# A change to a kernel

A Trainium2 kernel in raw Bass. Each change is traced through the code before it is run; then its result is given, and at the end why.

## The inputs

From the reference program:

~~~python
kernel_name = 'mk_flamingo_gated_d4_seqx_r4_c07a69'
~~~

The reference program's inputs, by name, type and shape:

~~~text
x: float32 [32, 112, 256]
ctx_1024: float32 [32, 375, 256]
mask_BxS2_bk0: bool [32, 375]
mask_BxSxS2_fk0: float32 [32, 112, 375]
mask_BxS2_bf1: bool [32, 375]
mask_BxSxS2_ik1: int32 [32, 112, 375]
g_xattn: float32 [4]
g_ffn: float32 [4]
L0_xattn_Wq: float32 [256, 256]
L0_xattn_bq: float32 [256]
L0_xattn_Wk: float32 [256, 256]
L0_xattn_bk: float32 [256]
L0_xattn_Wo: float32 [256, 256]
L0_xattn_bo: float32 [256]
L0_ffn_Wr: float32 [256, 8]
L0_ffn_norm_w: float32 [8, 256]
L0_ffn_Wg: float32 [8, 256, 512]
L0_ffn_Wu: float32 [8, 256, 512]
L0_ffn_Wd: float32 [8, 512, 256]
L0_ffn_f_norm: float32 [256]
L0_ffn_fWg: float32 [256, 128]
L0_ffn_fWu: float32 [256, 128]
L0_ffn_fWd: float32 [128, 256]
L1_ffn_ew: float32 [6, 3]
L1_ffn_act_w: float32 [6]
L1_ffn_We: float32 [20, 256, 256]
L1_ffn_be: float32 [20, 256]
L1_ffn_Wq: float32 [6, 256, 256]
L1_ffn_Wk: float32 [6, 256, 256]
L1_ffn_Wv: float32 [6, 256, 256]
L1_ffn_Wo: float32 [6, 256, 256]
L1_ffn_ln_g: float32 [256]
L1_ffn_ln_b: float32 [256]
L2_xattn_Wq: float32 [256, 256]
L2_xattn_bq: float32 [256]
L2_xattn_Wk: float32 [256, 256]
L2_xattn_bk: float32 [256]
L2_xattn_Wv: float32 [256, 256]
L2_xattn_bv: float32 [256]
L2_xattn_Wo: float32 [256, 256]
L2_xattn_bo: float32 [256]
L2_ffn_ternary_weight: int32 [256, 256]
L2_ffn_bias: float32 [256]
L2_ffn_act_scale: float32 []
L3_xattn_gamma: float32 [256]
L3_xattn_beta: float32 [256]
L3_ffn_router_w: float32 [8, 256]
L3_ffn_router_b: float32 [8]
L3_ffn_expert_weights: float32 [8, 256, 256]
~~~

## The kernel

This version passes the check below. Parts that the changes do not touch are left out, as marked.

~~~python
import concourse.bass as bass
from concourse import mybir
from itertools import count as counter
F32 = mybir.dt.float32
U32 = mybir.dt.uint32
I32 = mybir.dt.int32
U8 = mybir.dt.uint8
ALU = mybir.AluOpType
ACT = mybir.ActivationFunctionType
AX = mybir.AxisListType
B, S, D, L = 32, 112, 256, 375
P = 128
DC = D // P
KC = 3
KR = L // KC
# ... lines 16 to 25 left out
def sb(nc, name, shape, dtype):
    return nc.alloc_sbuf_tensor(f"{name}_{next(SERIAL)}", shape, dtype)
# ... lines 28 to 43 left out
def opening_storage(k, o):
    nc = k.nc
    o.wq = sb(nc, "l0_wq", [P, DC, D], F32)
    o.wk = sb(nc, "l0_wk", [P, DC, D], F32)
    o.bq = sb(nc, "l0_bq", [P, DC], F32)
    o.bk = sb(nc, "l0_bk", [P, DC], F32)
    o.bqk = sb(nc, "l0_bqk", [P, DC], F32)
    o.bo = sb(nc, "l0_bo", [S, D], F32)
    names = ("gates_loaded tanh_done zeroed consts_ready zeros_ready weights_loaded columns_loaded product_ready columns_ready bias_product "
             "a_copied gbo_done columns_copied")
    o.s = {n: sem(nc, n) for n in names.split()}
    o.PRODUCT, o.COLUMNS, o.BIAS = 6, 4, 5
def opening_loads(k, w, o, sp):
# ... lines 57 to 64 left out
    for t, src in ((o.wq, k.inputs["L0_xattn_Wq"]), (o.wk, k.inputs["L0_xattn_Wk"])):
# ... lines 66 to 79 left out
def opening_constants(k, w, o, s, pool):
    pool.memset(k.ident[:, :], 0.0)
    pool.memset(k.tri[:, :], 1.0).then_inc(o.s["zeroed"], 1)
    pool.memset(k.ones[:, :], 1.0)
# ... lines 84 to 92 left out
    pool.wait_ge(s["mean_done"], 4)
    pool.tensor_scalar(w.var_eps[:, 0:4], w.mean_var[:, 0:4, 1], LN_EPS, None, ALU.add).then_inc(s["eps_added"], 1)
    pool.wait_ge(s["eps_added"], 1)
    pool.tensor_tensor(w.rstd[:, 0:4], w.var_eps[:, 0:4], k.neg_half[0:S, 0:4], ALU.pow).then_inc(s["rstd_done"], 1)
def opening_gates(k, o, act):
    act.dma_start(k.gates[:, 0:4], row(k.inputs["g_xattn"]).partition_broadcast(P)).then_inc(o.s["gates_loaded"], 16)
    act.dma_start(k.gates[:, 4:8], row(k.inputs["g_ffn"]).partition_broadcast(P)).then_inc(o.s["gates_loaded"], 16)
    act.dma_start(o.bq[:, :], (k.inputs["L0_xattn_bq"])).then_inc(o.s["columns_loaded"], 16)
    act.dma_start(o.bk[:, :], (k.inputs["L0_xattn_bk"])).then_inc(o.s["columns_loaded"], 16)
    act.dma_start(o.bo[:, :], row(k.inputs["L0_xattn_bo"]).partition_broadcast(S)).then_inc(o.s["columns_loaded"], 16)
    for j in range(2):
# ... lines 104 to 110 stand in the diff
        dve.wait_ge(k.x_loaded[j // 2], 16)
        dve.bn_stats(w.stats[:, j, :], batch(k.x_sb, j)).then_inc(s["stats_done"], 1)
        dve.wait_ge(s["stats_done"], j + 1)
        dve.bn_aggr(w.mean_var[:, j, :], w.stats[:, j, :]).then_inc(s["mean_done"], 1)
    dve.wait_ge(o.s["columns_loaded"], 48)
    dve.tensor_tensor(o.bqk[:, :], o.bq[:, :], o.bk[:, :], ALU.mult).then_inc(o.s["bias_product"], 1)
    dve.wait_ge(s["rstd_done"], 1)
    for j in range(2):
        norm(j)
    dve.wait_ge(o.s["product_ready"], 1)
# ... lines 121 to 130 stand in the diff
def opening_products(k, o, pe):
    pe.wait_ge(o.s["consts_ready"], 1)
    pe.wait_ge(o.s["weights_loaded"], 32)
    for a in range(DC):
        cut = slice(a * P, (a + 1) * P)
        for c in range(DC):
            mm = pe.matmul(k.ps[:, o.PRODUCT + a, 0:D], o.wq[:, c, cut], o.wk[:, c, :], start=c == 0, stop=c == DC - 1)
    mm.then_inc(o.s["product_ready"], 1)
    pe.wait_ge(o.s["columns_loaded"], 48)
    for a in range(DC):
# ... lines 141 to 151 stand in the diff
    CT, XR, AHEAD, LAG = 4, 4, 10, 3
    with nc.cleanup_on_exit():
        w = Fields()
        w.pad = sb(nc, "pad", [S, B * L], U8)
# ... lines 156 to 162 stand in the diff
        w.wo_loaded = sem(nc, "wo_loaded")
        w.ctx_t_loaded = [sem(nc, f"ctx_t{j}_loaded") for j in range(CT)]
        stats = w.stats = sb(nc, "stats", [S, B, 6], F32)
        mean_var = w.mean_var = sb(nc, "mean_var", [S, B, 2], F32)
        var_eps = w.var_eps = sb(nc, "var_eps", [S, B], F32)
        rstd = w.rstd = sb(nc, "rstd", [S, B], F32)
        xn = w.xn = sb(nc, "xn", [S, XR, D], F32)
        xn_t = sb(nc, "xn_t", [P, 2, DC, S], F32)
        q_t = sb(nc, "q_t", [P, 2, DC, S], F32)
        qbk = sb(nc, "qbk", [S, B], F32)
        mask_f = sb(nc, "mask_f", [S, 2, L], F32)
        add = sb(nc, "add", [S, 2, L], F32)
        probs = sb(nc, "probs", [S, LAG, L], F32)
        neg_top = sb(nc, "neg_top", [S, LAG], F32)
        row_sum = sb(nc, "row_sum", [S, B], F32)
        gain = sb(nc, "gain", [S, B], F32)
# ... lines 179 to 196 stand in the diff
                opening_loads(k, w, o, sp)
                sp.wait_ge(o.s["zeros_ready"], 1)
                for j in range(CT, B):
                    sp.wait_ge(s["scores_done"], j - CT + 1)
# ... lines 201 to 216 left out
            def _(pool):
                def norm_scale(g):
                    cut = slice(g * GROUP, (g + 1) * GROUP)
                    pool.wait_ge(s["mean_done"], (g + 1) * GROUP)
                    pool.tensor_scalar(var_eps[:, cut], mean_var[:, cut, 1], LN_EPS, None, ALU.add).then_inc(s["eps_added"], 1)
                    pool.wait_ge(s["eps_added"], g + 1)
                    pool.tensor_tensor(rstd[:, cut], var_eps[:, cut], k.neg_half[0:S, 0:GROUP], ALU.pow).then_inc(s["rstd_done"], 1)
                def copy_mask(j):
                    if j == 0:
                        pool.wait_ge(k.pad_loaded, 16)
                    if j == 4:
                        pool.wait_ge(k.pad_rest_loaded, 16)
                    pool.tensor_copy(mask_f[:, j % 2, :], w.pad[:, j * L:(j + 1) * L]).then_inc(s["mask_copied"], 1)
# ... lines 230 to 236 stand in the diff
                def add_bias(j):
                    x = batch(k.x_sb, j)
                    if j == 0:
                        pool.wait_ge(o.s["gbo_done"], 1)
                    pool.wait_ge(s["normed"], j + 1)
                    pool.tensor_tensor(x, x, w.gbo[:, :], ALU.add).then_inc(s["bias_added"], 1)
# ... lines 243 to 279 left out
            def _(dve):
                def statistics(j):
# ... lines 282 to 285 left out
                    dve.bn_stats(stats[:, j, :], batch(k.x_sb, j)).then_inc(s["stats_done"], 1)
                    dve.wait_ge(s["stats_done"], j + 1)
                    dve.bn_aggr(mean_var[:, j, :], stats[:, j, :]).then_inc(s["mean_done"], 1)
                def norm(j):
                    dve.wait_ge(s["rstd_done"], j // GROUP + 1)
                    dve.wait_ge(s["mean_done"], j + 1)
# ... lines 292 to 300 stand in the diff
                    dve.wait_ge(s["masks_done"], j + 1)
                    if j >= LAG:
                        dve.wait_ge(s["probs_transposed"], j - LAG + 1)
                    dve.tensor_tensor_reduce(out=probs[:, v, :], in0=k.ps[0:S, SCORE + u, 0:L], in1=add[:, u, :], scale=1.0, scalar=BIG,
                                             op0=ALU.add, op1=ALU.min, accum_out=neg_top[:, v:v + 1]).then_inc(s["logits_done"], 1)
# ... lines 306 to 311 left out
                def residual(j):
                    x = batch(k.x_sb, j)
                    dve.wait_ge(s["gain_done"], j + 1)
                    dve.wait_ge(s["bias_added"], j + 1)
                    dve.wait_ge(s["out_done"], j + 1)
                    dve.scalar_tensor_tensor(x, k.ps[0:S, OUT + j % 2, 0:D], gain[:, j:j + 1], x, ALU.mult, ALU.add).then_inc(s["residual_done"], 1)
                def out_statistics(j):
                    dve.wait_ge(s["residual_done"], j + 1)
                    dve.bn_stats(m.stats[:, j, :], batch(k.x_sb, j)).then_inc(m.s["stats_done"], 1)
# ... lines 321 to 331 stand in the diff
                    if 0 <= j - LAG - 1 < B:
                        residual(j - LAG - 1)
                    if 0 <= j - 9 and (j - 9) % HB == 0 and (j - 9) // HB < 7:
                        for x in range(j - 9, j - 9 + HB):
                            token_norm(k, m, t, dve, x)
# ... lines 337 to 341 left out
                        dve.wait_ge(s["att_copied"], G * g + 18)
                        token_rows(k, m, t, dve, g, PLACES)
                    if j < B:
                        mask_scores(j)
                    if 0 <= j - LAG + 1 < B:
# ... lines 347 to 352 stand in the diff
                        out_statistics(j - LAG - 1)
                        out_mean(j - LAG - 1)
                    if 0 <= g and j == G * g + 18:
                        token_pick(k, m, t, dve, g)
                    if 0 <= g < 2 and j == G * g + 21:
# ... lines 358 to 372 left out
            def _(act):
                def copy_xn(j):
                    u = j % 2
                    act.wait_ge(s["xn_transposed"], j + 1)
                    if j >= 2:
                        act.wait_ge(s["q_done"], j - 1)
                    act.activation(xn_t[:, u, :, :], k.ps[:, XNT, 0:DC * S].rearrange("p (c q) -> p c q", c=DC), ACT.Copy).then_inc(s["xn_t_copied"], 1)
                def copy_q(j):
                    u = j % 2
                    act.wait_ge(s["q_done"], j + 1)
                    if j == 0:
                        act.wait_ge(o.s["columns_copied"], 1)
                    if j >= 2:
                        act.wait_ge(s["scores_done"], j - 1)
                    for a in range(DC):
                        ins = act.activation(q_t[:, u, a, :], k.ps[:, Q, a * S:(a + 1) * S], ACT.Identity, bias=w.c0[:, a:a + 1])
                    ins.then_inc(s["q_copied"], 1)
                def exp(j):
                    v = j % LAG
                    act.wait_ge(s["logits_done"], j + 1)
                    act.activation(probs[:, v, :], probs[:, v, :], ACT.Exp, bias=neg_top[:, v:v + 1], scale=-1.0,
                                   accum_out=row_sum[:, j:j + 1]).then_inc(s["probs_done"], 1)
# ... lines 395 to 406 left out
                def copy_xt(b):
                    act.wait_ge(t.s["transposed"], b + 1)
                    act.wait_ge(s["xn_transposed"], min(b + TOKENS + 3, B))
# ... lines 410 to 418 left out
                for j in range(B + LAG):
# ... lines 420 to 437 left out
                    if j == 20:
                        act.wait_ge(m.s["shared_loaded"], 80)
                        for c in range(DC):
                            act.activation(m.fwu[:, c, :], m.fwu[:, c, :], ACT.Copy, scale=m.f_norm[:, c:c + 1])
            @block.tensor
            def _(pe):
                def transpose_xn(j):
                    pe.wait_ge(s["normed"], j + 1)
                    if j:
                        pe.wait_ge(s["xn_t_copied"], j)
                    for c in range(DC):
                        mm = pe.transpose(k.ps[:, XNT, c * S:(c + 1) * S], xn[:, j % XR, c * P:(c + 1) * P], k.ident[0:S, 0:S])
                    mm.then_inc(s["xn_transposed"], 1)
                def project_q(j):
                    u = j % 2
# ... lines 453 to 467 stand in the diff
                    pe.wait_ge(s["q_copied"], j + 1)
                    pe.wait_ge(w.ctx_t_loaded[j % CT], 16 * (j // CT + 1))
                    if j >= 2:
                        pe.wait_ge(s["logits_done"], j - 1)
# ... lines 472 to 482 left out
                def transpose_token(b):
                    pe.wait_ge(t.s["normed"], b + 1)
                    pe.wait_ge(s["xn_t_copied"], min(b + TOKENS + 2, B))
# ... lines 486 to 558 left out
def routed_statistics(k, r, dve, j):
    dve.bn_stats(r.stats[:, j, :], batch(k.x_sb, j)).then_inc(r.stats_done, 1)
    if j % NB:
        dve.wait_ge(r.stats_done, j)
        dve.bn_aggr(r.mean_var[:, j - 1, :], r.stats[:, j - 1, :]).then_inc(r.mean_done, 1)
def last_routed_mean(k, r, dve, j):
    dve.wait_ge(r.stats_done, j + 1)
    dve.bn_aggr(r.mean_var[:, j, :], r.stats[:, j, :]).then_inc(r.mean_done, 1)
def routed_scales(k, r, pool, h):
    cut = slice(NB * h, NB * (h + 1))
    pool.wait_ge(r.mean_done, NB * (h + 1))
    pool.tensor_scalar(r.var_eps[:, cut], r.mean_var[:, cut, 1], LN_EPS, None, ALU.add).then_inc(r.eps_added, 1)
    pool.wait_ge(r.eps_added, h + 1)
    pool.tensor_tensor(r.rstd[:, cut], r.var_eps[:, cut], k.neg_half[0:S, 0:NB], ALU.pow).then_inc(r.rstd_done, 1)
def first_routed_shifts(k, r, pool):
    cut = slice(0, NB)
    pool.tensor_scalar(r.neg_mean[:, cut], r.mean_var[:, cut, 0], -1.0, None, ALU.mult).then_inc(r.means_negated, 1)
    pool.wait_ge(r.means_negated, 1)
    pool.wait_ge(r.rstd_done, 1)
    pool.tensor_tensor(r.shift[:, cut], r.neg_mean[:, cut], r.rstd[:, cut], ALU.mult).then_inc(r.shifts_done, 1)
def first_routed_norm(k, r, act, j):
    act.wait_ge(r.shifts_done, 1)
    act.activation(r.xn[:, j, :], batch(k.x_sb, j), ACT.Identity, bias=r.shift[:, j:j + 1], scale=r.rstd[:, j:j + 1]).then_inc(r.normed, 1)
def routed_transpose(k, r, pe, j):
    pe.wait_ge(r.normed, j + 1)
    if j >= 2:
        pe.wait_ge(r.xt_copied, j - 1)
    for a in range(DC):
        mm = pe.transpose(k.ps[:, R_XT + j % 2, a * S:(a + 1) * S], r.xn[:, j % NB, a * P:(a + 1) * P], k.ident[0:S, 0:S])
    mm.then_inc(r.transposed, 1)
def routed_copy(k, r, act, j):
    act.wait_ge(r.transposed, j + 1)
    act.activation(r.xn_t[:, j, :, :], k.ps[:, R_XT + j % 2, 0:DC * S].rearrange("p (a t) -> p a t", a=DC), ACT.Copy).then_inc(r.xt_copied, 1)
def routed_logits(k, r, pe, j, at):
# ... lines 593 to 595 left out
    for c in range(DC):
        mm = pe.matmul(k.ps[0:S, R_LOGITS, at:at + E3], r.xn_t[:, j, c, :], r.rw_t[:, c, :], start=c == 0, stop=c == DC - 1)
    mm.then_inc(r.logits_done, 1)
def routed_storage(k, r):
# ... lines 600 to 611 left out
    r.xn = sb(nc, "xn", [S, NB, D], F32)
    r.xn_t = sb(nc, "xn_t", [P, B, DC, S], F32)
    r.means_negated = sem(nc, "means_negated")
    r.shifts_done = sem(nc, "shifts_done")
    r.normed = sem(nc, "normed")
# ... lines 617 to 619 left out
    r.stats_done = sem(nc, "stats_done")
    r.mean_done = sem(nc, "mean_done")
    r.eps_added = sem(nc, "eps_added")
    r.rstd_done = sem(nc, "rstd_done")
# ... lines 624 to 627 left out
MASKED_CT, MASKED_MR = 4, 3
def masked_storage(k, e):
# ... lines 630 to 641 left out
    names = "stats_done mean_done eps_added rstd_done"
# ... lines 643 to 648 left out
def masked_scale(k, e, pool, g):
    cut = slice(4 * g, 4 * (g + 1))
    pool.wait_ge(e.s["mean_done"], 4 * (g + 1))
    pool.tensor_scalar(e.var_eps[:, cut], e.mean_var[:, cut, 1], LN_EPS, None, ALU.add).then_inc(e.s["eps_added"], 1)
    pool.wait_ge(e.s["eps_added"], g + 1)
    pool.tensor_tensor(e.rstd[:, cut], e.var_eps[:, cut], k.neg_half[0:S, 0:4], ALU.pow).then_inc(e.s["rstd_done"], 1)
def masked_statistics(k, e, dve, j):
    dve.bn_stats(e.stats[:, j, :], batch(k.x_sb, j)).then_inc(e.s["stats_done"], 1)
    dve.wait_ge(e.s["stats_done"], j + 1)
    dve.bn_aggr(e.mean_var[:, j, :], e.stats[:, j, :]).then_inc(e.s["mean_done"], 1)
def masked_attention(k, r, e):
    nc = k.nc
    layer = 3
    SCALE = D ** -0.5
    MASKED = 9e15
    CT, MR, LAG, XR, AHEAD = MASKED_CT, MASKED_MR, 3, 4, 10
    with nc.cleanup_on_exit():
        xn = sb(nc, "xn", [S, XR, D], F32)
        xn_t = sb(nc, "xn_t", [P, 2, DC, S], F32)
        size = sb(nc, "size", [S, 2, L], F32)
        masked = sb(nc, "masked", [S, 1], F32)
        add = sb(nc, "add", [S, 2, L], F32)
# ... lines 671 to 681 left out
        XNT, SCORE, PT, OUT = 0, 2, 4, 6
        GROUP = 4
        names = ("rows_scaled normed xn_transposed xn_t_copied scores_done masked_ready sized add_done "
# ... lines 685 to 688 left out
        with nc.Block() as block:
# ... lines 690 to 703 left out
            def _(pool):
                def add_beta(j):
# ... lines 706 to 708 left out
                    pool.wait_ge(s["normed"], j + 1)
# ... lines 710 to 736 left out
            def _(dve):
                def norm(j):
                    dve.wait_ge(e.s["rstd_done"], j // GROUP + 1)
                    dve.wait_ge(e.s["mean_done"], j + 1)
                    if j >= XR:
                        dve.wait_ge(s["xn_transposed"], j - XR + 1)
                    dve.tensor_scalar(xn[:, j % XR, :], batch(k.x_sb, j), e.mean_var[:, j, 0:1], e.rstd[:, j:j + 1], ALU.subtract, ALU.mult).then_inc(s["normed"], 1)
                def mask_scores(j):
# ... lines 745 to 753 left out
                    dve.tensor_tensor_reduce(out=probs[:, v, :], in0=kept[:, u, :], in1=add[:, u, :], scale=1.0, scalar=BIG,
                                             op0=ALU.add, op1=ALU.min, accum_out=neg_top[:, v:v + 1]).then_inc(s["logits_done"], 1)
# ... lines 756 to 782 left out
                for j in range(B + LAG + 1):
# ... lines 784 to 789 left out
                    if j + XR < B:
                        norm(j + XR)
# ... lines 792 to 800 left out
            def _(act):
                def add_mask(j):
# ... lines 803 to 808 left out
                    act.activation(add[:, u, :], size[:, u, :], ACT.Relu, bias=masked[:, :], scale=-MASKED).then_inc(s["add_done"], 1)
                def copy_xn(j):
                    u = j % 2
                    act.wait_ge(s["xn_transposed"], j + 1)
                    if j >= 2:
                        act.wait_ge(s["scores_done"], j - 1)
                    act.activation(xn_t[:, u, :, :], k.ps[:, XNT + u, 0:DC * S].rearrange("p (c q) -> p c q", c=DC), ACT.Copy,
                                   scale=-SCALE).then_inc(s["xn_t_copied"], 1)
                def exp(j):
                    v = j % LAG
                    act.wait_ge(s["logits_done"], j + 1)
                    act.activation(probs[:, v, :], probs[:, v, :], ACT.Exp, bias=neg_top[:, v:v + 1], scale=-1.0,
                                   accum_out=row_sum[:, j:j + 1]).then_inc(s["probs_done"], 1)
# ... lines 822 to 860 left out
            def _(pe):
                def transpose_xn(j):
                    u = j % 2
                    pe.wait_ge(s["normed"], j + 1)
                    if j >= 2:
                        pe.wait_ge(s["xn_t_copied"], j - 1)
                    for c in range(DC):
                        mm = pe.transpose(k.ps[:, XNT + u, c * S:(c + 1) * S], xn[:, j % XR, c * P:(c + 1) * P], k.ident[0:S, 0:S])
                    mm.then_inc(s["xn_transposed"], 1)
                def scores(j):
                    u = j % 2
                    pe.wait_ge(s["xn_t_copied"], j + 1)
# ... lines 873 to 875 left out
                    for c in range(DC):
                        mm = pe.matmul(k.ps[0:S, SCORE + u, 0:L], xn_t[:, u, c, :], ctx_t[:, j % CT, c, :], start=c == 0, stop=c == DC - 1)
# ... lines 878 to 897 left out
                for j in range(B + LAG):
# ... lines 899 to 902 left out
                    if j == B + 1:
                        pe.wait_ge(s["xn_t_copied"], B)
# ... lines 905 to 934 left out
def searched_storage(k, net):
    nc = k.nc
    net.wq, net.wqh, net.wkh, net.wv, net.wo = (sb(nc, name, [P, NODES, DC, D], F32) for name in ("wq", "wqh", "wkh", "wv", "wo"))
# ... lines 938 to 946 left out
    names = "stats_done mean_done eps_added rstd_done scalars_loaded rows_loaded be_scaled rows_scaled ends_scaled"
# ... lines 948 to 950 left out
    def load_raw(sp, n):
        c, i = divmod(n, 5)
        t, src = ((net.wq, k.inputs["L1_ffn_We"][edges[c][0][0]]), (net.wqh, k.inputs["L1_ffn_Wq"][c]), (net.wkh, k.inputs["L1_ffn_Wk"][c]),
# ... lines 954 to 968 left out
def mixture_weights(k, w):
# ... lines 970 to 989 left out
    names = ("shared_loaded norms_loaded iota_ready stats_done mean_done vars_scaled xr_scales_done sizes_done vars_shifted "
             "token_rstd_done r_invs_done")
    w.s = {n: sem(nc, n) for n in names.split()}
def token_half_scales(k, w, pool, n):
    cut = slice(n * HB, (n + 1) * HB)
    pool.wait_ge(w.s["mean_done"], (n + 1) * HB)
# ... lines 996 to 999 left out
    cut = slice(g * G, (g + 1) * G)
# ... lines 1001 to 1006 left out
    cut = slice(g * G, (g + 1) * G)
# ... lines 1008 to 1011 left out
def routing_storage(k, w, net):
    nc = k.nc
    t = Fields()
    homes = (net.wq, net.wqh, net.wkh, net.wv)
# ... lines 1016 to 1054 left out
    names = ("normed transposed xt_copied logits_done logits_taken logits_read exps_done routes_done places_done places_read dve_step put_ready self_added")
# ... lines 1056 to 1063 left out
def each(col, width):
    return col.unsqueeze(2).broadcast_to([S, G, width])
def token_norm(k, w, t, dve, x):
    g, j = divmod(x, G)
    dve.wait_ge(w.s["xr_scales_done"], x // HB + 1)
    dve.tensor_scalar(t.xr[g][:, j, :], k.x_sb[:, x, :], w.mean_var[:, x, 0:1], w.xr_scale[:, x:x + 1], ALU.subtract, ALU.mult).then_inc(t.s["normed"], 1)
def token_shift(k, w, t, dve, g, at):
    cut = slice(g * G, (g + 1) * G)
# ... lines 1072 to 1080 left out
def token_pick(k, w, t, dve, g):
# ... lines 1082 to 1092 left out
    for r in range(TOP_K):
        ins = dve.tensor_tensor(t.route[:, r, :, :], w.iota[:, :].unsqueeze(1).broadcast_to([S, G, E]), each(t.best_f[:, :, r], E), ALU.is_equal)
# ... lines 1095 to 1098 left out
def token_places(k, w, t, pe, g, at):
# ... lines 1100 to 1103 left out
    pe.matmul(at.rearrange("p (g e) -> p g e", g=G), k.ones[0:S, 0:S], w.counts[:, :].unsqueeze(1).broadcast_to([S, G, E]), start=False, stop=False)
    for j in range(G - 1):
        mm = pe.matmul(at[:, (j + 1) * E:G * E].rearrange("p (g e) -> p g e", e=E), k.ones[0:S, 0:S],
                       t.routes[:, j, :].unsqueeze(1).broadcast_to([S, G - 1 - j, E]), start=False, stop=j == G - 2)
    mm.then_inc(t.s["places_done"], 1)
def token_rows(k, w, t, dve, g, at):
# ... lines 1110 to 1112 left out
    ins = dve.scalar_tensor_tensor(t.place, place_ps, float(CAPACITY - 1), w.base[:, :].unsqueeze(1).broadcast_to([S, G, E]), ALU.min, ALU.add)
# ... lines 1114 to 1129 left out
    cut = slice(g * G, (g + 1) * G)
# ... lines 1131 to 1147 left out
def route_tokens(k, w, net, t):
# ... lines 1149 to 1151 left out
    with nc.cleanup_on_exit():
# ... lines 1153 to 1160 left out
        with nc.Block() as block:
# ... lines 1162 to 1237 left out
            def _(pe):
                def transpose(q):
# ... lines 1240 to 1242 left out
                    for i in range(HB):
                        pe.wait_ge(t.s["normed"], G * LAST + h * HB + i + 1)
# ... lines 1245 to 1290 left out
def run_experts(k, w, net):
# ... lines 1292 to 1294 left out
    with nc.cleanup_on_exit():
# ... lines 1296 to 1305 left out
        with nc.Block() as block:
# ... lines 1307 to 1326 left out
            def _(pool):
# ... lines 1328 to 1339 left out
                for c in range(NODES):
                    pool.wait_ge(net.raw_loaded[c], 80)
                    pool.tensor_scalar(net.wq[:, c, :, :], net.wq[:, c, :, :], net.ew[:, 3 * c:3 * c + 1], None, ALU.mult).then_inc(net.s["ends_scaled"], 1)
# ... lines 1343 to 1347 left out
            def _(act):
                def copy_rows(u):
# ... lines 1350 to 1354 left out
                    for c in range(DC):
                        ins = act.activation(rows_t[:, u % 2, c, :], k.ps[:, RT + c, :], ACT.Copy, scale=w.norm[:, u // UNITS_E, c:c + 1])
# ... lines 1357 to 1426 left out
def gathered_attention(k, w, net):
    nc = k.nc
    SCALE = D ** -0.5
    STEEP = 1e7
    CT, MR, LAG, XR, FR = 4, 3, 3, 4, 5
# ... lines 1432 to 1437 left out
    with nc.cleanup_on_exit():
# ... lines 1439 to 1447 left out
        xn = sb(nc, "xn", [S, XR, D], F32)
        xn_t = sb(nc, "xn_t", [P, 2, DC, S], F32)
        keep = sb(nc, "keep", [S, 2, L], F32)
        add = sb(nc, "add", [S, 2, L], F32)
# ... lines 1452 to 1458 left out
        XNT, SCORE, PT, OUT, PRODUCT, BIAS = 0, 1, 3, 4, 6, 7
# ... lines 1460 to 1462 left out
        names = ("ones_ready added stats_done mean_done eps_added rstd_done normed xn_transposed xn_t_copied scores_done keep_done add_done "
# ... lines 1464 to 1471 left out
        with nc.Block() as block:
# ... lines 1473 to 1503 left out
            def _(pool):
# ... lines 1505 to 1510 left out
                def norm_scale(g):
                    j0, j1 = GROUPS[g]
                    cut = slice(j0, j1)
                    pool.wait_ge(s["mean_done"], j1)
                    pool.tensor_scalar(var_eps[:, cut], mean_var[:, cut, 1], LN_EPS, None, ALU.add).then_inc(s["eps_added"], 1)
                    pool.wait_ge(s["eps_added"], g + 1)
                    pool.tensor_tensor(rstd[:, cut], var_eps[:, cut], k.neg_half[0:S, 0:j1 - j0], ALU.pow).then_inc(s["rstd_done"], 1)
# ... lines 1518 to 1527 left out
                pool.wait_ge(net.s["mean_done"], NB)
                pool.tensor_scalar(w.var_eps[:, 0:NB], net.mean_var[:, :, 1], LN_EPS, None, ALU.add).then_inc(net.s["eps_added"], 1)
                pool.wait_ge(net.s["eps_added"], 1)
                pool.tensor_tensor(net.rstd[:, :], w.var_eps[:, 0:NB], k.neg_half[0:S, 0:NB], ALU.pow).then_inc(net.s["rstd_done"], 1)
                pool.wait_ge(net.s["rstd_done"], 1)
            @block.vector
            def _(dve):
# ... lines 1535 to 1541 left out
                def statistics(j):
                    dve.wait_ge(s["added"], TOP_K * (j + 1))
                    dve.bn_stats(stats[:, j, :], batch(k.x_sb, j)).then_inc(s["stats_done"], 1)
                    dve.wait_ge(s["stats_done"], j + 1)
                    dve.bn_aggr(mean_var[:, j, :], stats[:, j, :]).then_inc(s["mean_done"], 1)
                def norm(j):
                    dve.wait_ge(s["rstd_done"], group_of[j] + 1)
                    dve.wait_ge(s["mean_done"], j + 1)
                    if j >= XR:
                        dve.wait_ge(s["xn_transposed"], j - XR + 1)
                    dve.tensor_scalar(xn[:, j % XR, :], batch(k.x_sb, j), mean_var[:, j, 0:1], rstd[:, j:j + 1], ALU.subtract, ALU.mult).then_inc(s["normed"], 1)
                def mask_scores(j):
# ... lines 1554 to 1563 left out
                    dve.tensor_tensor_reduce(out=probs[:, v, :], in0=kept[:, u, :], in1=add[:, u, :], scale=1.0, scalar=BIG,
                                             op0=ALU.add, op1=ALU.min, accum_out=neg_top[:, v:v + 1]).then_inc(s["logits_done"], 1)
# ... lines 1566 to 1576 left out
                def next_statistics(j):
                    dve.wait_ge(s["residual_done"], j + 1)
                    dve.bn_stats(w.stats[:, j, :], batch(k.x_sb, j)).then_inc(net.s["stats_done"], 1)
                    dve.wait_ge(net.s["stats_done"], j + 1)
                    dve.bn_aggr(net.mean_var[:, j, :], w.stats[:, j, :]).then_inc(net.s["mean_done"], 1)
                def copy_biases():
                    dve.wait_ge(s["products_done"], PRODUCTS)
                    biases = k.ps[:, BIAS, 0:OUT_BIAS].rearrange("p (c i a) -> p c i a", i=3, a=DC)
# ... lines 1585 to 1622 left out
            def _(act):
                def add_mask(j):
# ... lines 1625 to 1628 left out
                    act.activation(add[:, u, :], mask_in[:, j // 2 % MR, u, :], ACT.Relu, bias=minus_one[:, :], scale=-1.0).then_inc(s["add_done"], 1)
                def keep_mask(j):
# ... lines 1631 to 1634 left out
                    act.activation(keep[:, u, :], add[:, u, :], ACT.Relu, bias=one[:, :], scale=-STEEP).then_inc(s["keep_done"], 1)
                def copy_xn(j):
                    u = j % 2
                    act.wait_ge(s["xn_transposed"], j + 1)
                    if j >= 2:
                        act.wait_ge(s["scores_done"], j - 1)
                    act.activation(xn_t[:, u, :, :], k.ps[:, XNT, 0:DC * S].rearrange("p (c q) -> p c q", c=DC), ACT.Copy,
                                   scale=-SCALE).then_inc(s["xn_t_copied"], 1)
                def exp(j):
                    v = j % LAG
                    act.wait_ge(s["logits_done"], j + 1)
                    act.activation(probs[:, v, :], probs[:, v, :], ACT.Exp, bias=neg_top[:, v:v + 1], scale=-1.0,
                                   accum_out=row_sum[:, j:j + 1]).then_inc(s["probs_done"], 1)
                def copy_probs_t(j):
# ... lines 1649 to 1652 left out
                    act.activation(probs_t[:, u, :, :], k.ps[0:KR, PT, 0:KC * S].rearrange("p (c q) -> p c q", c=KC), ACT.Copy,
                                   scale=k.tg[0:KR, 1:2]).then_inc(s["probs_t_copied"], 1)
                def copy_product(q):
                    c, i = divmod(q, 3)
                    act.wait_ge(s["products_done"], q + 1)
                    act.activation((net.wqh, net.wkh, net.wv)[i][:, c, :, :], k.ps[:, product_bank(q), :].rearrange("p (a d) -> p a d", a=DC), ACT.Copy,
                                   scale=net.ew[:, q:q + 1]).then_inc(s["products_copied"], 1)
# ... lines 1660 to 1679 left out
            def _(pe):
                def transpose_xn(j):
                    pe.wait_ge(s["normed"], j + 1)
                    if j >= 1:
                        pe.wait_ge(s["xn_t_copied"], j)
                    for c in range(DC):
                        mm = pe.transpose(k.ps[:, XNT, c * S:(c + 1) * S], xn[:, j % XR, c * P:(c + 1) * P], k.ident[0:S, 0:S])
                    mm.then_inc(s["xn_transposed"], 1)
                def scores(j):
                    u = j % 2
                    pe.wait_ge(s["xn_t_copied"], j + 1)
# ... lines 1691 to 1778 left out
    m.bq, m.bk, m.bv = (k.ctx_sb[:, 7, 0, 2 * i:2 * i + DC] for i in range(3))
# ... lines 1780 to 1785 left out
def searched_network(k, w, m):
    nc = k.nc
    edges = searched_edges()
    with nc.cleanup_on_exit():
# ... lines 1790 to 1797 left out
        xn = sb(nc, "xn", [S, PAIR, D], F32)
# ... lines 1799 to 1810 left out
        EVEN, ODD, SCORE, PT = 0, 1, 2, 6
# ... lines 1812 to 1836 left out
        with nc.Block() as block:
# ... lines 1838 to 1847 left out
            def _(pool):
# ... lines 1849 to 1856 left out
                pool.tensor_copy(m.bv_wide, m.bv.unsqueeze(2).broadcast_to([P, DC, S])).then_inc(m.s["bv_spread"], 1)
# ... lines 1858 to 1903 left out
            def _(dve):
                dve.wait_ge(w.s["mean_done"], NB)
                dve.wait_ge(w.s["rstd_done"], 1)
                for j in range(NB):
                    dve.tensor_scalar(first_input(j // PAIR)[:, j % PAIR, :], batch(k.x_sb, j), w.mean_var[:, j, 0:1], w.rstd[:, j:j + 1],
                                      ALU.subtract, ALU.mult).then_inc(s["normed"], 1)
# ... lines 1910 to 1914 left out
                def subtract_top(m):
# ... lines 1916 to 1923 left out
                    dve.tensor_tensor(probs[:, m % 2, :, :, :], scores,
                                      top[:, :, :].unsqueeze(3).broadcast_to([S, 4, PAIR * HQ, S]), ALU.subtract).then_inc(s["diff_done"], 1)
# ... lines 1926 to 1986 left out
            def _(act):
# ... lines 1988 to 2027 left out
                def exp(m):
                    act.wait_ge(s["diff_done"], m + 1)
                    act.activation(probs[:, m % 2, :, :, :], probs[:, m % 2, :, :, :], ACT.Exp, scale=HD ** -0.5).then_inc(s["probs_done"], 1)
# ... lines 2031 to 2049 left out
            def _(pe):
                def transpose_input(g):
                    if g < STREAMS:
                        pe.wait_ge(s["normed"], PAIR * (g + 1))
# ... lines 2054 to 2181 left out
    f.scale = sb(nc, "scale", [P, 1], F32)
# ... lines 2183 to 2192 left out
def ternary_scales(k, f, pool, g):
    p0, p1 = TERNARY_GROUPS[g]
    cut = slice(2 * p0, 2 * p1)
    pool.wait_ge(f.s["mean_done"], 2 * p1)
    pool.tensor_scalar(f.var_eps[:, cut], f.mean_var[:, cut, 1], LN_EPS, None, ALU.add).then_inc(f.s["eps_added"], 1)
    pool.wait_ge(f.s["eps_added"], g + 1)
    pool.tensor_tensor(f.rstd[:, cut], f.var_eps[:, cut], k.neg_half[0:S, 0:2 * (p1 - p0)], ALU.pow).then_inc(f.s["rstd_done"], 1)
    pool.wait_ge(f.s["rstd_done"], g + 1)
# ... lines 2201 to 2207 left out
def ternary_statistics(k, f, dve, j):
    dve.bn_stats(f.stats[:, j, :], k.x_sb[:, j, :]).then_inc(f.s["stats_done"], 1)
    dve.wait_ge(f.s["stats_done"], j + 1)
    dve.bn_aggr(f.mean_var[:, j, :], f.stats[:, j, :]).then_inc(f.s["mean_done"], 1)
def many_headed_attention(k, w, f):
    nc = k.nc
    with nc.cleanup_on_exit():
# ... lines 2215 to 2221 left out
        xn = sb(nc, "xn", [S, 2, D], F32)
        xn_t = sb(nc, "xn_t", [P, DC, S], F32)
# ... lines 2224 to 2226 left out
        add = sb(nc, "add", [S, 2, L], F32)
# ... lines 2228 to 2234 left out
        SCORE, PT, ATT, SMALL = 0, 4, 6, 7
# ... lines 2236 to 2241 left out
        with nc.Block() as block:
            @block.sync
            def _(sp):
                sp.dma_start(w.pad[:, :], k.inputs["mask_BxS2_bf1"].rearrange("(a b) k -> a (b k)", a=1).partition_broadcast(S)).then_inc(w.pad_loaded, 16)
                for j in range(2, B):
                    if j == 4:
                        sp.dma_start(f.ternary_i[:, :, :], k.inputs["L2_ffn_ternary_weight"]).then_inc(f.s["weights_loaded"], 16)
                        sp.dma_start(f.scale[:, :], row(k.inputs["L2_ffn_act_scale"]).partition_broadcast(P)).then_inc(f.s["rows_loaded"], 16)
# ... lines 2250 to 2254 left out
            def _(pool):
                for j in range(B):
                    u = j % 2
                    x = batch(k.x_sb, j)
                    pool.wait_ge(s["mean_done"], j + 1)
                    pool.tensor_scalar(var_eps[:, u:u + 1], mean_var[:, u, 1:2], LN_EPS, None, ALU.add).then_inc(s["eps_added"], 1)
                    pool.wait_ge(s["eps_added"], j + 1)
                    pool.tensor_tensor(rstd[:, u:u + 1], var_eps[:, u:u + 1], k.neg_half[0:S, 0:1], ALU.pow).then_inc(s["rstd_done"], 1)
                    pool.wait_ge(s["rstd_done"], j + 1)
                    if j >= 2:
                        pool.wait_ge(s["xn_transposed"], j - 1)
                    pool.tensor_scalar(xn[:, u, :], x, mean_var[:, u, 0:1], rstd[:, u:u + 1], ALU.subtract, ALU.mult).then_inc(s["normed"], 1)
# ... lines 2267 to 2270 left out
                    pool.tensor_copy(mask_f[:, :], w.pad[:, j * L:(j + 1) * L]).then_inc(s["mask_copied"], 1)
                    pool.wait_ge(s["mask_copied"], j + 1)
                    pool.tensor_scalar(add[:, u, :], mask_f[:, :], -BIG, BIG, ALU.mult, ALU.add).then_inc(s["masks_done"], 1)
                    if j == 0:
                        pool.wait_ge(s["gbo_ready"], 1)
                    pool.tensor_tensor(x, x, w.gbo, ALU.add).then_inc(s["bias_added"], 1)
# ... lines 2277 to 2285 left out
            def _(dve):
                def statistics(j):
                    if j >= 2:
                        dve.wait_ge(s["normed"], j - 1)
                    dve.bn_stats(stats[:, j % 2, :], batch(k.x_sb, j)).then_inc(s["stats_done"], 1)
                    dve.wait_ge(s["stats_done"], j + 1)
                    dve.bn_aggr(mean_var[:, j % 2, :], stats[:, j % 2, :]).then_inc(s["mean_done"], 1)
# ... lines 2293 to 2564 left out
def ternary_layer(k, f, e):
    nc = k.nc
    PAIRS = B // 2
    AHEAD = 6
    XT, OUT, OUTS = 0, 2, 4
# ... lines 2570 to 2682 left out
def routed_layer(k, r):
    nc = k.nc
    with nc.cleanup_on_exit():
        xn, xn_t = r.xn, r.xn_t
# ... lines 2687 to 2706 left out
        with nc.Block() as block:
# ... lines 2708 to 2717 left out
            def _(dve):
# ... lines 2719 to 2768 left out
                def scale(g):
# ... lines 2770 to 2873 left out
        k.ones = sb(nc, "ones", [P, P], F32)
# ... lines 2875 to 2889 left out
        k.ps = nc.alloc_psum_tensor("ps", [P, 8, 512], F32)
# ... lines 2891 to 2974 left out
~~~

## The check

Each version is built for the chip and then run in the instruction-level simulator with its race detector on. The run must end, and the outputs must be finite and agree with the reference within bounds. A version can fail by a data race, a semaphore race, a deadlock, NaN or inf, wrong values, a read of memory that it has not written, or a refusal by the build. The simulator fills memory that was never written with NaN and refuses most reads of bytes that still belong to an earlier tile.

## Change 1, to the kernel above

~~~diff
--- before.py
+++ after.py
@@ -104,7 +104,7 @@
         act.dma_start(k.ctx_sb[:, j, :, :], k.inputs["ctx_1024"][j]).then_inc(k.ctx_first[j], 16)
     act.wait_ge(o.s["gates_loaded"], 32)
     act.activation(k.tg[:, :], k.gates[:, :], ACT.Tanh).then_inc(o.s["tanh_done"], 1)
-def opening_vectors(k, w, o, s, dve):
+def opening_vectors(k, w, o, s, dve, query_bias):
     def norm(j):
         dve.tensor_scalar(w.xn[:, j, :], batch(k.x_sb, j), w.mean_var[:, j, 0:1], w.rstd[:, j:j + 1], ALU.subtract, ALU.mult).then_inc(s["normed"], 1)
     for j in range(4):
@@ -121,10 +121,14 @@
     dve.tensor_scalar(w.a0[:, :, :], k.ps[:, o.PRODUCT:o.PRODUCT + 2, 0:D], -1.0, None, ALU.mult).then_inc(o.s["a_copied"], 1)
     dve.wait_ge(o.s["columns_ready"], 1)
     dve.tensor_scalar(w.c0[:, :], k.ps[:, o.COLUMNS, 0:DC], -1.0, None, ALU.mult).then_inc(o.s["columns_copied"], 1)
-    dve.tensor_scalar(w.wqk[:, :], k.ps[:, o.COLUMNS, 8:8 + DC], -1.0, None, ALU.mult).then_inc(o.s["columns_copied"], 1)
+    dve.tensor_scalar(w.wqk, k.ps[0:S, o.BIAS, D:2 * D], -1.0, None, ALU.mult).then_inc(o.s["columns_copied"], 1)
     dve.tensor_scalar(w.bqbk[:, :], k.ps[0:S, o.BIAS, 0:1], -1.0, None, ALU.mult).then_inc(o.s["columns_copied"], 1)
     for j in range(2, 4):
         norm(j)
+    dve.wait_ge(o.s["columns_copied"], 3)
+    dve.wait_ge(s["normed"], 4)
+    for j in range(4):
+        query_bias(j)
     dve.wait_ge(o.s["tanh_done"], 1)
     dve.tensor_scalar(w.gbo[:, :], o.bo[:, :], k.tg[0:S, 0:1], None, ALU.mult).then_inc(o.s["gbo_done"], 1)
     dve.wait_ge(o.s["columns_copied"], 3)
@@ -141,11 +145,11 @@
         cut = slice(a * P, (a + 1) * P)
         for c in range(DC):
             pe.matmul(k.ps[:, o.COLUMNS, a:a + 1], o.wk[:, c, cut], o.bq[:, c:c + 1], start=c == 0, stop=c == DC - 1)
-        for c in range(DC):
-            pe.matmul(k.ps[:, o.COLUMNS, 8 + a:9 + a], o.wq[:, c, cut], o.bk[:, c:c + 1], start=c == 0, stop=c == DC - 1)
     pe.wait_ge(o.s["bias_product"], 1)
     for c in range(DC):
-        mm = pe.matmul(k.ps[0:S, o.BIAS, 0:1], k.ones[:, 0:S], o.bqk[:, c:c + 1], start=c == 0, stop=c == DC - 1)
+        pe.matmul(k.ps[0:S, o.BIAS, 0:1], k.ones[:, 0:S], o.bqk[:, c:c + 1], start=c == 0, stop=c == DC - 1)
+    for c in range(DC):
+        mm = pe.matmul(k.ps[0:S, o.BIAS, D:2 * D], o.bk[:, c:c + 1].broadcast_to([P, S]), o.wq[:, c, :], start=c == 0, stop=c == DC - 1)
     mm.then_inc(o.s["columns_ready"], 1)
 def first_attention(k, m, t):
     nc = k.nc
@@ -156,7 +160,6 @@
         w.a0 = sb(nc, "a0", [P, DC, D], F32)
         w.wo_t = sb(nc, "wo_t", [P, DC, D], F32)
         w.c0 = sb(nc, "c0", [P, DC], F32)
-        w.wqk = sb(nc, "wqk", [P, DC], F32)
         w.bqbk = sb(nc, "bqbk", [S, 1], F32)
         w.gbo = sb(nc, "gbo", [S, D], F32)
         w.ctx_t = sb(nc, "ctx_t", [P, CT, DC, L], F32)
@@ -179,18 +182,19 @@
         probs_t = sb(nc, "probs_t", [KR, 2, KC, S], F32)
         att_t = sb(nc, "att_t", [P, 2, DC, S], F32)
         XNT, Q, SCORE, PT, ATT, OUT = 0, 1, 2, 4, 5, 6
-        QBK = 500
         TOKENS, ROUTED = 10, 3 * G
         XT = 256
         LOGITS, PLACES = (k.ps[0:S, ATT, 256 + i * G * E:256 + (i + 1) * G * E] for i in range(2))
         GROUP = 4
         fill = k.queue.rearrange("(n p r) d -> n p (r d)", n=k.zero_dmas, p=P)
-        names = ("stats_done mean_done eps_added rstd_done normed bias_added xn_transposed xn_t_copied q_done q_copied qbk_copied mask_copied masks_done "
+        names = ("stats_done mean_done eps_added rstd_done normed bias_added xn_transposed xn_t_copied q_done q_copied qbk_done mask_copied masks_done "
                  "scores_done logits_done probs_done probs_transposed probs_t_copied att_done att_copied out_done inv_done gain_done residual_done")
         s = {n: sem(nc, n) for n in names.split()}
         ctx_loaded = [sem(nc, f"ctx{j}_loaded") for j in range(NB)]
         o = Fields()
         opening_storage(k, o)
+        w.wqk = o.wk[0:S, 0, :]
+        weighted = o.wq[0:S, :, :]
         with nc.Block() as block:
             @block.sync
             def _(sp):
@@ -230,7 +234,7 @@
                 def masks(j):
                     u = j % 2
                     pool.wait_ge(s["mask_copied"], j + 1)
-                    pool.wait_ge(s["qbk_copied"], j + 1)
+                    pool.wait_ge(s["qbk_done"], j + 1)
                     if j >= 2:
                         pool.wait_ge(s["logits_done"], j - 1)
                     pool.tensor_scalar(add[:, u, :], mask_f[:, u, :], BIG, qbk[:, j:j + 1], ALU.mult, ALU.add).then_inc(s["masks_done"], 1)
@@ -292,9 +296,11 @@
                     if j >= XR:
                         dve.wait_ge(s["xn_transposed"], j - XR + 1)
                     dve.tensor_scalar(xn[:, j % XR, :], batch(k.x_sb, j), mean_var[:, j, 0:1], rstd[:, j:j + 1], ALU.subtract, ALU.mult).then_inc(s["normed"], 1)
-                def copy_qbk(j):
-                    dve.wait_ge(s["q_copied"], j + 1)
-                    dve.tensor_scalar(qbk[:, j:j + 1], k.ps[0:S, Q, QBK:QBK + 1], w.bqbk[:, :], None, ALU.add).then_inc(s["qbk_copied"], 1)
+                def query_bias(j):
+                    if j >= 2:
+                        dve.wait_ge(s["qbk_done"], j - 1)
+                    dve.tensor_tensor_reduce(out=weighted[:, j % 2, :], in0=xn[:, j % XR, :], in1=w.wqk, scale=1.0, scalar=w.bqbk[:, :],
+                                             op0=ALU.mult, op1=ALU.add, accum_out=qbk[:, j:j + 1]).then_inc(s["qbk_done"], 1)
                 def mask_scores(j):
                     u, v = j % 2, j % LAG
                     dve.wait_ge(s["scores_done"], j + 1)
@@ -321,11 +327,8 @@
                 def out_mean(j):
                     dve.wait_ge(m.s["stats_done"], j + 1)
                     dve.bn_aggr(m.mean_var[:, j, :], m.stats[:, j, :]).then_inc(m.s["mean_done"], 1)
-                opening_vectors(k, w, o, s, dve)
-                copy_qbk(0)
+                opening_vectors(k, w, o, s, dve, query_bias)
                 for j in range(B + LAG + 1):
-                    if j + 1 < B:
-                        copy_qbk(j + 1)
                     if j == 0:
                         for i in range(GROUP, 2 * GROUP):
                             statistics(i)
@@ -347,6 +350,8 @@
                         row_gain(j - LAG + 1)
                     if j + XR < B:
                         norm(j + XR)
+                        dve.wait_ge(s["normed"], j + XR + 1)
+                        query_bias(j + XR)
                     for i in range(2 * GROUP if j == 0 else j + AHEAD, min(j + AHEAD + 1, B)):
                         statistics(i)
                     if 0 <= j - LAG - 1:
@@ -453,15 +458,12 @@
                     pe.wait_ge(s["xn_t_copied"], j + 1)
                     if j:
                         pe.wait_ge(s["q_copied"], j)
-                        pe.wait_ge(s["qbk_copied"], j)
                     else:
                         pe.wait_ge(o.s["a_copied"], 1)
                         pe.wait_ge(o.s["columns_copied"], 3)
                     for a in range(DC):
                         for c in range(DC):
-                            pe.matmul(k.ps[:, Q, a * S:(a + 1) * S], w.a0[:, c, a * P:(a + 1) * P], xn_t[:, u, c, :], start=c == 0, stop=c == DC - 1)
-                    for c in range(DC):
-                        mm = pe.matmul(k.ps[0:S, Q, QBK:QBK + 1], xn_t[:, u, c, :], w.wqk[:, c:c + 1], start=c == 0, stop=c == DC - 1)
+                            mm = pe.matmul(k.ps[:, Q, a * S:(a + 1) * S], w.a0[:, c, a * P:(a + 1) * P], xn_t[:, u, c, :], start=c == 0, stop=c == DC - 1)
                     mm.then_inc(s["q_done"], 1)
                 def scores(j):
                     u = j % 2
~~~

### Trace

1. The diff, in order.
- `opening_vectors` takes `query_bias`.
- The `w.wqk` copy now reads `k.ps[0:S, o.BIAS, D:2 * D]`, bank 5, instead of bank 4. After `norm(2)` and `norm(3)` come two waits and four `query_bias` calls.
- PE loses the COLUMNS 8+a groups and gains a 256-column group in BIAS.
- The `wqk` tensor [P, DC] goes. `w.wqk` becomes `o.wk[0:S, 0, :]`, and `weighted` is `o.wq[0:S, :, :]`.
- `QBK` goes, and `qbk_copied` becomes `qbk_done`.
- Pool `masks` waits on `qbk_done`.
- `copy_qbk` becomes `query_bias`, a `tensor_tensor_reduce`. Its calls move from trip j (for j+1) to after `norm(j + XR)`.
- `project_q` loses its `qbk_copied` wait and the QBK matmuls.

2. The new BIAS group: bank, columns and bits. Columns 256 to 511 fp32 are bytes 1024 to 2047 of bank 5, so the output stays in one bank. The one-column group closes before the second opens. Does the second `start` spoil column 0? The Trainium skill's PSUM page says a first matmul clears written-bits over the bank and quadrants, not data, and nothing accumulates onto column 0 afterwards. In the second group c=0 overwrites and c=1 adds, with no other start between them. Both results stand.

3. Operands and arithmetic of that group. The stationary operand is `o.bk[:, c:c + 1].broadcast_to([P, S])`, 128 partitions by 112 columns with step 0. The moving operand is `o.wq[:, c, :]`, 128 by 256. The output is [112, 256]. Entry [s, n] is the sum over c and p of bk[p,c]·wq[p,c,n], the same for every s. The old code put the same numbers down the partitions at COLUMNS 8+a, with n = a·128+m. Transposing that layout is what a per-row dot product along the free dimension needs. `columns_loaded` at 48 is waited on by PE before this, and `weighted` has not yet overwritten `wq`.

4. Overwriting `o.wk` and `o.wq`. `o.wk` is last read by the COLUMNS matmuls and `o.wq` by the new group. The increment `mm.then_inc(o.s["columns_ready"], 1)` now sits on the last matmul of the new group. Matmuls complete in program order on TensorE, so this increment covers every read of both tensors. DVE runs `dve.wait_ge(o.s["columns_ready"], 1)` before writing `w.wqk`, and only later writes `weighted`. The weight DMAs were awaited by PE through `weights_loaded` at 32, so they are ordered before as well. No printed line uses the two tensors again.

5. Opening reads on DVE. The Trainium skill's VectorE page warns that a same-engine read after write needs a semaphore. `query_bias(0)` reads `w.wqk`, `w.bqbk` and `xn[0]`. Three `columns_copied` increments remain (c0, wqk, bqbk), and `dve.wait_ge(o.s["columns_copied"], 3)` precedes. `norm` runs for 0, 1, 2, 3, so `normed` reaches 4 and `dve.wait_ge(s["normed"], 4)` can be met by DVE's own finished work. ACT's wait of `columns_copied` at 1 still means c0, which is issued first on one FIFO queue.

6. What does `query_bias` compute? The kernel's existing call uses `op0=ALU.add, op1=ALU.min, scalar=BIG` and takes `accum_out` as the row minimum, so `scalar` acts as the start of the reduction. With mult and add the result is the sum of xn·wqk plus bqbk. Both wqk and bqbk carry the factor -1.0, as before, so `qbk` keeps its value up to fp32 order. `w.bqbk` is [112, 1], fp32, one value per partition. The skill describes such pointer scalars, but does not say that this particular instruction's `scalar` takes one. All operands are [112, 256] in SBUF starting at partition 0, so no quadrants are mixed. The output shares no bytes with either input.

7. `weighted` slots: j=0 and j=1 use different halves. j=2 waits `qbk_done` >= 1, so call 0 is done; j=3 waits >= 2; j=31 waits >= 30, covering call 29. Increments come from DVE alone, in order, so no wait can be met by the wrong one. `qbk` columns are distinct.

8. Is `xn` overwritten while `query_bias` reads it? `norm(4)` in trip 0 writes slot 0, read by `query_bias(0)`. In that trip `mask_scores(0)` first runs `dve.wait_ge(s["masks_done"], 1)`. Pool raises this after `pool.wait_ge(s["qbk_done"], 1)`, so call 0 has ended. In trip 15, `norm(19)` reuses slot 3 after `masks_done` >= 16, which implies `qbk_done` >= 16, through call 15. The final reuse, trip 27 with `norm(31)`, has 28 in both. PE's read is still guarded by `xn_transposed`.

9. Loop reads: `norm(j + 4)` is followed by a wait of `normed` at j+5, exactly the number issued, then `query_bias(j + 4)`. Calls are 0..3 in the opening and 4..31 in trips 0..27: 32 in all, each raising `qbk_done` once. Pool's last wait is for 32.

10. Deadlock question. `mask_scores(j)` needs `masks(j)`, which needs call j, issued in trip j-4 or in the opening. That call needs `norm(j)`, which needs `xn_transposed` j-3, an older row. The opening calls wait only on DVE's own instructions, and precede the `tanh_done` wait without depending on it. No cycle appears.

11. Waits that went away. The `q_copied` wait in `copy_qbk` guarded DVE's read of the Q bank; that read is gone. PE's `qbk_copied` wait protected the same read. ACT's read of Q remains guarded by `pe.wait_ge(s["q_copied"], j)`. Did Pool use the old chain to protect `add`? Its explicit `logits_done` wait at j-1 remains. `mask_f`: the old wait in `masks(j)` implied `masks_done` only through `masks(j-2)`; the reuse by `copy_mask` depends on a loop order that is left out. The token code on bank 5 has an explicit `att_copied` wait printed; the rest is left out.

12. PE in `project_q`: `mm` is now assigned in the inner loop, so `q_done` rides on a=1, c=1, after all reads of `xn_t` by the projection. DVE reads bank 5 after `columns_ready`, and PE waits `columns_copied` at 3 before its main loop reuses banks 4 and 5. No bank collision is visible.

13. Space falls by the small `wqk` tensor; the aliases allocate nothing. No printed line still names `QBK`, `copy_qbk` or `qbk_copied`.

14. Weighing: no certain fault was found. The riskiest new access is the reuse of `xn` slots under `query_bias`, closed by `dve.wait_ge(s["masks_done"], j + 1)` through Pool's `qbk_done` wait. What remains is whether the builder takes a pointer scalar in the reduction and what the left-out lines hold. The forecast is that the version should pass.

Verdict before the run: it passes the check (chance of passing: 83 in 100).

### Result

The version passed the check. It also gave the right result on a Trainium2 chip.

## Why change 1 passed

A near version failed with a data race:

~~~text
RaceCondition: Single-core race (core 0)
WRITE(l0_wq_178) without proper synchronization with prior op WRITE(l0_wq_178) which is DVE instruction #18, but this WRITE is only synchronized with DVE instructions through #17.
Prior Instruction I-646 : DVE TENSOR_TENSOR_REDUCE wait:S[normed_150]>=4 out=[dt.float32@l0_wq_178_set:[[512, 112], [1, 256]], dt.float32@qbk_137_set:[[32, 112], [1, 1]]] in=[dt.float32@xn_134_set:[[1024, 112], [1, 256]], dt.float32@l0_wk_179_set:[[512, 112], [1, 256]], dt.float32@bqbk_122_set:[[1, 112], [1, 1]], 1] isa_opcode=174 verify=True op_name=TENSOR_TENSOR_REDUCE rd1_en=True subdim=0 shape=CustomDveShape.TTSS imm2=0.0 row=1 perf_max=0 stateful=False 
[cut]
~~~

From that version to this one:

~~~diff
--- before.py
+++ after.py
@@ -195,5 +195,5 @@
         opening_storage(k, o)
         w.wqk = o.wk[0:S, 0, :]
-        weighted = o.wq[0:S, 0, :]
+        weighted = o.wq[0:S, :, :]
         with nc.Block() as block:
             @block.sync
@@ -298,5 +298,7 @@
                     dve.tensor_scalar(xn[:, j % XR, :], batch(k.x_sb, j), mean_var[:, j, 0:1], rstd[:, j:j + 1], ALU.subtract, ALU.mult).then_inc(s["normed"], 1)
                 def query_bias(j):
-                    dve.tensor_tensor_reduce(out=weighted, in0=xn[:, j % XR, :], in1=w.wqk, scale=1.0, scalar=w.bqbk[:, :],
+                    if j >= 2:
+                        dve.wait_ge(s["qbk_done"], j - 1)
+                    dve.tensor_tensor_reduce(out=weighted[:, j % 2, :], in0=xn[:, j % XR, :], in1=w.wqk, scale=1.0, scalar=w.bqbk[:, :],
                                              op0=ALU.mult, op1=ALU.add, accum_out=qbk[:, j:j + 1]).then_inc(s["qbk_done"], 1)
                 def mask_scores(j):
~~~

The easiest break was the scratch product that every `query_bias` call must write although only `accum_out` is used. Its bytes are `weighted`, an alias of `o.wq`.

In the near version every call wrote one row, `o.wq[0:S, 0, :]`, and the four opening calls had no wait between them. The message's prior write, I-646, waits `normed` >= 4, writes `l0_wq_178` and is DVE instruction #18. Counting the opening gives 8 statistics instructions, 1 bias product, 2 norms, 4 copies and 2 norms, 17 in all, so #18 is `query_bias(0)`. The message says the later write is synchronized only through #17. The other instruction is cut from the message; likely it is `query_bias(1)`.

Here `weighted[:, j % 2, :]` gives calls 0 and 1 separate rows. `dve.wait_ge(s["qbk_done"], j - 1)` makes call 2 wait for 1 increment and call 31 for 30, so the row's previous writer has finished.

The rule comes from the message: a second VectorE write to the same bytes needs a wait or an explicit drain covering the first, even though one engine issues both. The Trainium skill's VectorE page measures stale same-engine reads after writes. No printed line reads `weighted`, so harm on a chip from the near version is not run and not shown.

The trace in hindsight. Step 7 decided it: it worked out both rows and the waits 1, 2 and 30, which close the near version's fault. 

Step 14 ranked the `xn` slots as riskiest; the near run broke on `weighted` instead, a place step 7 had already closed.

The result settles the doubts in steps 6 and 14: the build accepts `scalar=w.bqbk[:, :]`, and values agree with the reference, on the chip as well.

Step 11 rested on left-out Pool loop order for `mask_f` and on partly left-out token code for bank 5. The check found no race in either.

To carry over. When a change adds a repeated VectorE instruction with a discarded full-size output, check that calls writing the same scratch bytes are separated by a wait covering the earlier write, even though the same engine issues both and no printed line reads the bytes.
